# A change to a kernel

A Trainium2 kernel in raw Bass. Each change is traced through the code before it is run; then its result is given, and at the end why.

## The inputs

The reference program's inputs, by name, type and shape:

~~~text
x: float32 [16, 128, 256]
ctx_512: float32 [16, 128, 128]
itok_BxS2xS_0_7: int32 [16, 128, 128]
L0_attn_W_Q: float32 [16, 256, 64]
L0_attn_b_Q: float32 [16, 64]
L0_attn_W_K: float32 [16, 256, 64]
L0_attn_b_K: float32 [16, 64]
L0_attn_W_V: float32 [16, 256, 64]
L0_attn_b_V: float32 [16, 64]
L0_attn_W_O: float32 [16, 64, 256]
L0_attn_b_O: float32 [256]
L0_xattn_proj_in: float32 [8, 512, 256]
L0_xattn_proj_out: float32 [8, 256, 512]
L0_ffn_router_w: float32 [256, 16]
L0_ffn_wg_r: float32 [16, 256, 64]
L0_ffn_wu_r: float32 [16, 256, 64]
L0_ffn_wd_r: float32 [16, 64, 256]
L0_ffn_wg_s: float32 [2, 256, 128]
L0_ffn_wu_s: float32 [2, 256, 128]
L0_ffn_wd_s: float32 [2, 128, 256]
L1_attn_Wqkv: float32 [256, 768]
L1_attn_Wproj: float32 [256, 256]
L1_attn_bproj: float32 [256]
L1_xattn_Wq: float32 [256, 256]
L1_xattn_bq: float32 [256]
L1_xattn_Wk: float32 [128, 256]
L1_xattn_bk: float32 [256]
L1_xattn_Wv: float32 [128, 256]
L1_xattn_bv: float32 [256]
L1_xattn_Wo: float32 [256, 256]
L1_xattn_bo: float32 [256]
L1_ffn_gate_w: float32 [8, 256]
L1_ffn_gate_b: float32 [8]
L1_ffn_rms_w: float32 [8]
L1_ffn_w1: float32 [8, 256, 512]
L1_ffn_b1: float32 [8, 512]
L1_ffn_w2: float32 [8, 512, 256]
L1_ffn_b2: float32 [8, 256]
~~~

## The kernel

This version passes the check below. Parts that the changes do not touch are left out, as marked.

~~~python
import math
import concourse.bass as bass
from concourse import mybir
DT = mybir.dt
F32, F32R, BF16, I32 = DT.float32, DT.float32r, DT.bfloat16, DT.int32
ACT = mybir.ActivationFunctionType
ALU = mybir.AluOpType
AX = mybir.AxisListType
P = 128
B, S, D = 16, 128, 256
DC = D // P
GB = 4
NG = B // GB
GT = GB * S
H = 16
QH = 4
NQ = GB * H // QH
E_OUT, E_HID = 8, 512
HC = E_HID // P
R_N, R_MID, SH_HID = 16, 64, 256
# ... lines 21 to 25 left out
HD = 16
# ... lines 27 to 29 left out
class Region:
    def __init__(self, nc, start, size):
        self.nc, self.start, self.at, self.end = nc, start, start, start + size
    def place(self, name, shape, dt):
        size = 1
        for n in shape[1:]:
            size *= n
        size = (size * (2 if dt == BF16 else 4) + 31) // 32 * 32
        t = self.nc.alloc_sbuf_tensor_at(name, shape, dt, offset=self.at)
        self.at += size
        assert self.at <= self.end, (name, self.at - self.start)
        return t
    def again(self):
        return Region(self.nc, self.start, self.end - self.start)
class Stage:
    pass
def router_products(nc, out, xh, xl, w, n):
    both = [w[:, i, :, :].rearrange("p t n -> p (t n)") for i in range(DC)]
    nc.tensor.matmul(out, xh[0], both[0], start=True, stop=False)
    for i in range(DC):
        nc.tensor.matmul(out[:, 0:n], xl[i], w[:, i, 0, :], start=False, stop=False)
    return nc.tensor.matmul(out, xh[1], both[1], start=False, stop=True)
# ... lines 52 to 57 left out
def program(nc, x_in, ctxT_in, itokT_in, w_a1, w_e1i, w_e1o, w_ffn, w_a4, w_a5, w_e6i, w_e6o,
# ... lines 59 to 63 left out
    KB = 1024
    keep = Region(nc, base, 34 * KB)
    r3 = Region(nc, keep.end, 16 * KB)
    r1 = Region(nc, r3.end, 64 * KB)
    r2 = Region(nc, r1.end, nc.sbuf_usable_end - r1.end - 64)
# ... lines 69 to 76 left out
    gates = keep.place("gates", [P, B, E_OUT], F32)
    bq5 = keep.place("bq5", [P, DC], F32)
    rw = keep.place("rw", [P, DC, 2, R_N], F32R)
    gw = keep.place("gw", [P, DC, 2, E_OUT], F32R)
# ... lines 81 to 93 left out
    ps = nc.alloc_psum_tensor("ps", [P, 8, GT], F32)
    def pair(region, name, shape):
        return region.place(name + "_h", shape, F32R), region.place(name + "_l", shape, F32R)
    wA1 = pair(r1, "wA1", [P, 8 * RAW])
    r1b = r1.again()
    FU = (2 * DC + 2) * FC * P // 8
    wF = pair(r1b, "wF", [P, 8 * FU])
    r1c = r1.again()
    n_Qs = r1c.place("nQs", [P, PAIRS, GB, S], F32R)
    a5_at = r1c.at
    wA5 = pair(r1c, "wA5", [P, 1536])
    slots6 = [pair(r1c, f"w6_{i}", [P, 2 * RAW]) for i in range(2)]
    n_XB = r1c.place("nXB", [P, GB, D], F32)
    n_at = r2.end // 32 * 32 - 32 * KB - 2 * GB * H * ZW * 4
    n_end = Region(nc, n_at, r2.end - n_at)
# ... lines 109 to 111 left out
    wA4 = pair(r3, "wA4", [P, 2048])
# ... lines 113 to 118 left out
    b2rows = r3b.place("b2rows", [P, E_OUT, D], F32)
    b2sum = r3b.place("b2sum", [P, D], F32)
    ebase = r3b.place("ebase", [P, GB, E_OUT], F32)
    lgT = r3b.place("lgT", [P, 2, GT], F32)
# ... lines 123 to 154 left out
    wo4 = Region(nc, r3.start + (2048 + 1536) * 4, 2 * KB).place("wo4", [P, DC * D], F32)
    wo5 = Region(nc, a5_at + (1536 + 1024) * 4, 2 * KB).place("wo5", [P, DC * D], F32)
# ... lines 157 to 160 left out
    GW, WT, NGW, NP = 2, 2 * S, B // 2, 2 * B
    W = Stage()
# ... lines 163 to 170 left out
    W.XT = [pair(m, "wXT0", [P, DC, WT]), None]
    W.V[0] = m.place("wV0", [P, GW, H, 64], F32)
    m2_hidden_at = w_slot(1)
    m.at += 8 * KB
# ... lines 175 to 177 left out
    W.zT = pair(m, "wzT", [P, 8, S])
# ... lines 179 to 183 left out
    W.XT[1] = pair(m, "wXT1", [P, DC, WT])
    a1_raw = raw + [Region(nc, m2_hidden_at + 4 * i * KB, 4 * KB).place(f"a1raw{i + 2}", [P, RAW], F32) for i in range(6)]
    a1_loaded = raw_loaded + [sem(f"a1_loaded{i + 2}") for i in range(6)]
    W.s = signals("w", "g_full xt_hi g_evac bq_ready s_full s_max p_exp rec_done p_ready pt_full pt_ready z_full zt_hi zt_ready "
# ... lines 188 to 193 left out
    def w_of_step(p):
# ... lines 195 to 197 left out
        own, later = [("v", (G, j)) for j in range(4)], G + 1 < NGW
        q, key = ([(kind, (G + 1, j)) for j in range(4)] if later else [] for kind in "qk")
        if not later:
            return ([own[0:1], own[1:2], [], own[2:3]], [own[3:4], [], [], []], [[], [], [], []], [[], [], [], []])[k]
        return ([own[0:1], own[1:2], [("x", (G + 1, 0))], own[2:3]],
                [q[0:1], q[1:2], [], q[2:3]],
                [q[3:4], key[0:1], [], key[1:2]],
                [key[2:3], key[3:4], [], own[3:4]])[k]
# ... lines 206 to 219 left out
    def w_sync(sp):
        s = W.s
        for j in range(NG):
            if j >= 2:
                sp.wait_ge(s["gates_done"], (j - 1) * GB * E_OUT)
            load_ctx(sp, j, ctxg1[:, j % 2, :, :].rearrange("p b s -> p (b s)"), W.ctx_loaded[j % 2])
            sp.dma_start(itokg[:, j % 2, :, :].rearrange("p b s -> p (b s)"),
                         itokT_in[:, j * GT:(j + 1) * GT]).then_inc(W.ctx_loaded[j % 2], 16)
    def load_ctx(sp, g, to, done):
        sp.dma_start(to, ctxT_in[:, bass.ds(g * GT, GT)]).then_inc(done, 16)
    def w_pool(pool):
        s = W.s
        for p in range(NP + 6):
# ... lines 233 to 239 left out
            if 0 <= p - 1 < NP:
                pool.wait_ge(s["rec_done"], p)
                for half in range(2):
                    own = W.Pr[:, (p - 1) % 3, half, :, :]
                    scale = W.rec[:, (p - 1) % 3, half * QH:(half + 1) * QH]
                    nc.gpsimd.tensor_tensor(own, own, scale.unsqueeze(2).broadcast_to([P, QH, S]), ALU.mult).then_inc(s["p_ready"], 1)
# ... lines 246 to 249 left out
    def w_tensor(pe, after):
# ... lines 251 to 263 left out
        def project(G, kind, j):
            w, unit = (w_q, 0) if kind == "q" else (w_k, 2)
            xh, xl = W.XT[G % 2]
# ... lines 267 to 277 left out
        def project_v(G, j):
            b, half = divmod(j, 2)
            xh, xl = W.XT[G % 2]
# ... lines 281 to 373 left out
    def w_scalar(act, after):
        s = W.s
        def x_hi(G):
            F = w_fill(G, "x")
            act.wait_ge(s["g_full"], F + 1)
            nc.scalar.activation(W.XT[G % 2][0][:, :, :].rearrange("p a b -> p (a b)"), ps[:, WG0 + F % 2, :],
                                 ACT.Identity).then_inc(s["xt_hi"], 1)
# ... lines 381 to 388 left out
        def transposed_p(n):
            act.wait_ge(s["pt_full"], n + 1)
            nc.scalar.activation(W.PT[:, n % 2, :, :].rearrange("p a b -> p (a b)"), ps[:, WTB[n % 2], :],
                                 ACT.Identity).then_inc(s["pt_ready"], 1)
        def z_hi(p):
            act.wait_ge(s["z_full"], p + 1)
            nc.scalar.activation(W.zT[0][:, p % 2 * 4:p % 2 * 4 + 4, :].rearrange("p a b -> p (a b)"), ps[:, WZB, :],
                                 ACT.Identity).then_inc(s["zt_hi"], 1)
        x_hi(0)
        for k in A1_BY_ACT:
            act.wait_ge(a1_loaded[k], 16)
            nc.scalar.activation(wA1[0][:, k * RAW:(k + 1) * RAW], a1_raw[k][:, :], ACT.Identity).then_inc(split_act, 1)
# ... lines 401 to 420 left out
    def w_vector(v, link, split_first, extra, c2, after):
        s = W.s
        def fill(kind, i):
# ... lines 424 to 426 left out
            if kind == "x":
                v.wait_ge(s["xt_hi"], G + 1)
                xh, xl = (x[:, :, :].rearrange("p a b -> p (a b)") for x in W.XT[G % 2])
                last = nc.vector.tensor_tensor(xl, bank, xh.bitcast(F32), ALU.subtract)
            else:
# ... lines 432 to 440 left out
                else:
# ... lines 442 to 444 left out
                    last = nc.vector.tensor_tensor(W.V[G % 2][:, b, half * 8:(half + 1) * 8, :],
                                                   bank.rearrange("p (h e) -> p h e", h=8),
                                                   bv1[:, half * GT:(half + 1) * GT].rearrange("p (h e) -> p h e", h=8), ALU.add)
# ... lines 448 to 455 left out
        def z_lo(p):
            v.wait_ge(s["zt_hi"], p + 1)
            own = slice(p % 2 * 4, p % 2 * 4 + 4)
            nc.vector.tensor_tensor(W.zT[1][:, own, :].rearrange("p a b -> p (a b)"), ps[:, WZB, :],
                                    W.zT[0][:, own, :].rearrange("p a b -> p (a b)").bitcast(F32), ALU.subtract).then_inc(s["zt_ready"], 1)
        def gates_of(p, part):
# ... lines 462 to 465 left out
            for e in range(4 * u + 2 * part, 4 * u + 2 * part + 2):
                nc.vector.scalar_tensor_tensor(junk[:, :], itokg[:, j % 2, b % GB, :], float(e), ctxg1[:, j % 2, b % GB, :],
                                               ALU.is_equal, ALU.mult, accum_out=gates[:, b, e:e + 1]).then_inc(s["gates_done"], 1)
                v.wait_ge(s["gates_done"], b * E_OUT + e + 1)
# ... lines 470 to 517 left out
                fill(kind, i)
            for kind, i in w_following(p):
                if kind == "w":
                    split_unit(v, c2.first, i, cut(c2.slot0, i * RAW, RAW), RAW)
                elif kind == "x":
                    mix_transposed_x(v, c2, i)
                else:
                    after["u"](0, i)
        for b in range(B):
            if 2 * b + 5 >= NP + 5:
                norm_a(b)
                norm_b(b)
        v.wait_ge(s["x_done"], B)
    NU = 2 * NG * HC
    NG_STEPS = 13
    def mix_setup(tag, gelu, win, wout, first, pair0, per):
        c = Stage()
# ... lines 535 to 545 stand in the diff
            c.t1 = r3b.place(tag + "t1", [P, B], F32)
            c.t2 = r3b.place(tag + "t2", [P, B], F32)
            c.b1 = r3b.place(tag + "b1", [P, 2, HC], F32)
        else:
            c.slots = [pair(m, f"{tag}w{i}", [P, 2 * RAW]) for i in range(2)]
            c.slot0 = [Region(nc, r1.start + at * KB, 8 * KB).place(f"{tag}w{at}", [P, 2 * RAW], F32R) for at in (8, 40)]
        c.end, c.n = m.at, [0]
        c.s = signals(tag, "g_full xt_hi g_evac u_full hi_ready lo_ready d_full comb_done ln_var rstd_ready x_done "
                           "logits lt_taken lg_back lg_taken ex_ready step b1_ready b2_step half_full")
        return c
    M2 = mix_setup("m2", False, w_e1i, w_e1o, U_E0, U_PAIR, 6)
    M6 = mix_setup("m6", True, w_e6i, w_e6o, U_E6, U_PAIR6, 4)
    def load_unit(sp, base, k, src, ncols):
        sp.wait_ge(prep_done, base + (k - 1))
        sp.dma_start(raw[k % 2][:, 0:ncols], src).then_inc(raw_loaded[k % 2], 16)
    def split_unit(v, base, k, w, ncols, on=nc.vector, quarter=None, whole=None):
        v.wait_ge(raw_loaded[k % 2], (base + (k - k % 2)) * 8 + 16)
# ... lines 563 to 568 left out
        if whole is not None:
# ... lines 570 to 583 left out
    def mix_sync(sp, c):
        with sp.Fori(0, E_OUT // 2) as i:
            base = i * c.per + c.pair0
            odd, even = i * 2 + 1, (i * 2 + 2) % E_OUT
            load_unit(sp, base, 0, c.win[bass.ds(odd, 1)].rearrange("a p n -> (a p) n"), RAW)
            load_unit(sp, base, 1, c.wout[bass.ds(odd, 1)].rearrange("a p n -> (a p) n"), RAW)
            if not c.gelu:
# ... lines 591 to 595 left out
    def mix_order(c):
        start = [] if c.gelu else [("d", 0), ("d", 1)]
        beside = {7: [("b", 1), ("g", (1, 0))], 9: [("g", (1, 1))], 13: [("g", (2, 2))], 17: [("g", (3, 2))]} if c.gelu else {}
        for u in range(M_EARLY, NU):
# ... lines 600 to 602 left out
            if c.gelu and u == 6:
                start.append(("l", NG - 1))
            start.append(("d", u - 2))
            if u == 5:
                start += [("x", 6), ("x", 7)]
            start += beside.get(u, [])
            if u % HC == 2 and u >= HC + 2 and (c.gelu or u != HC + 2):
                start.append(("c", u // HC - 1))
            elif u == 2 * HC and not c.gelu:
                start.append(("c", 0))
        return start
    def mix_x_bank(c, k):
        return 5 if c.gelu and k < M_EARLY_X else 4 + k % 2
    def mix_tensor_parts(pe, c):
        def transposed_x(k):
            g, ch = divmod(k, DC)
            if ch == 0:
                pe.wait_ge(*((N.s["x_done"], (NG + g + 1) * GB) if c.gelu else (W.s["x_done"], (g + 1) * GB)))
            if k < 2 and not c.gelu:
# ... lines 622 to 629 stand in the diff
            pe.wait_ge(c.s["g_evac"], k + (2 if c.gelu and k < M_EARLY_X else 1))
            for j in range(GB):
# ... lines 632 to 646 stand in the diff
                last = nc.tensor.transpose(ps[:, 5, j * 2 * E_OUT:(j + 1) * 2 * E_OUT],
                                           lgT[0:2 * E_OUT, j // GB, j % GB * S:(j % GB + 1) * S], ident[0:2 * E_OUT, 0:2 * E_OUT])
            last.then_inc(c.s["lg_back"], 1)
        def up(i, u):
            e2, r = divmod(u, NG * HC)
            g, ch = divmod(r, HC)
            first = type(i) is int
            if first and ch == 0 and e2 == 0:
                pe.wait_ge(c.s["g_evac"], (g + 1) * DC + 2)
            if first and u < 2 and not c.gelu:
                pe.wait_ge(W.s["p_exp"], 2 * NP - 1 + u)
            if first and u == 0:
                pe.wait_ge(prep_done, c.first + 1)
            elif r == 0:
                pe.wait_ge(prep_done, i * c.per + (c.pair0 + 2 * e2))
            slot = c.slot0 if first and e2 == 0 else c.slots[e2]
            wh, wl = (t[:, 0:RAW].rearrange("p (k n) -> p k n", k=DC) for t in slot)
# ... lines 664 to 670 stand in the diff
            q, ch = divmod(u, HC)
            if type(i) is int and u == 0:
                pe.wait_ge(prep_done, c.pair0)
            pe.wait_ge(c.s["lo_ready"], i * NU + u + 3)
            if ch == 0:
                pe.wait_ge(c.s["comb_done"], i * (2 * B) + GB * (q + 1))
            slot = c.slot0 if type(i) is int and e2 == 0 else c.slots[e2]
            wh, wl = (t[:, RAW:2 * RAW].rearrange("p (k n) -> p k n", k=HC) for t in slot)
            for j in range(GB):
                acc = ps[:, (2, 6)[q % 2] + j // 2, (j % 2) * D:(j % 2 + 1) * D]
                last = split3(nc, acc, c.hT[0][:, ch, j * S:(j + 1) * S], c.hT[1][:, ch, j * S:(j + 1) * S],
                              wh[:, ch, :], wl[:, ch, :], ch == 0 and j % 2 == 0, ch == HC - 1 and j % 2 == 1,
                              skip_group_check=True)
                if halves and j % 2 == 1:
                    last.then_inc(c.s["half_full"], 1)
            if ch == HC - 1 and not halves:
                last.then_inc(c.s["d_full"], 1)
        return {"x": transposed_x, "l": logits, "b": logits_back, "u": up, "d": down}
    def mix_tensor(pe, c, parts, between=None):
        for kind, k in mix_order(c):
            if kind in "xlb":
                parts[kind](k)
            elif kind in "ud":
                parts[kind](0, k)
        up, down = parts["u"], parts["d"]
        with pe.Fori(1, E_OUT // 2) as i:
            for u in range(NU):
# ... lines 698 to 706 stand in the diff
            e2, ch = u // (NG * HC), u % HC
            if c.gelu and u == 0:
                act.wait_ge(c.s["b1_ready"], i + 1)
            act.wait_ge(c.s["u_full"], i * NU + u + 1)
            if c.gelu:
                bias = c.b1[:, e2, ch:ch + 1]
                nc.scalar.activation(c.h32[:, u % 2, :], ps[:, u % 2, :], ACT.Gelu, bias=bias)
                nc.scalar.activation(c.hT[0][:, ch, :], ps[:, u % 2, :], ACT.Gelu, bias=bias).then_inc(c.s["hi_ready"], 1)
            else:
                nc.scalar.activation(c.hT[0][:, ch, :], ps[:, u % 2, :], ACT.Relu).then_inc(c.s["hi_ready"], 1)
# ... lines 717 to 723 stand in the diff
        for kind, k in mix_order(c):
            if kind == "x":
                parts["x"](k)
            elif kind == "u":
                hidden(0, k)
        with act.Fori(1, E_OUT // 2) as i:
            for u in range(NU):
                hidden(i, u)
    def mix_pool(pool, c):
        if c.gelu:
            gate_root(pool, c, 1)
            pool.wait_ge(c.s["b2_step"], 4)
            pool.wait_ge(c.s["step"], NG_STEPS + 8)
            for g in range(2, NG):
                own = slice(g * GB, (g + 1) * GB)
                nc.gpsimd.tensor_tensor(c.ex[:, own, :], ebase[:, :, :], c.lg[:, own, :], ALU.pow).then_inc(c.s["ex_ready"], 1)
        groups = [slice(g * GB, (g + 1) * GB) for g in range(NG)]
        if c.gelu:
            groups[NG - 1:] = [slice(B - GB, B - 2), slice(B - 2, B)]
        for g, own in enumerate(groups):
            pool.wait_ge(c.s["ln_var"], g + 1)
            nc.gpsimd.tensor_tensor(rstd[:, own], veps[:, own], mhalf[:, own], ALU.pow).then_inc(c.s["rstd_ready"], 1)
    def gate_root(pool, c, half):
        own = slice(half * 8, half * 8 + 8)
        pool.wait_ge(c.s["step"], half * NG_STEPS + 4)
        nc.gpsimd.tensor_tensor(c.t2[:, own], c.t1[:, own], mhalf[:, own], ALU.pow).then_inc(c.s["rstd_ready"], 1)
# ... lines 750 to 757 left out
    def copy_logits(v, c, g):
        v.wait_ge(c.s["logits"], g + 1)
        nc.vector.tensor_copy(lgT[0:2 * E_OUT, g % 2, :], ps[0:2 * E_OUT, 5, :]).then_inc(c.s["lt_taken"], 1)
    def take_logits(v, c, half):
        v.wait_ge(c.s["lg_back"], half + 1)
        nc.vector.reduce_sum(c.ex[:, half * 8:half * 8 + 8, :],
                             ps[:, 5, 0:2 * GB * 2 * E_OUT].rearrange("p (b t e) -> p b e t", b=2 * GB, t=2), AX.X).then_inc(c.s["lg_taken"], 1)
    def gate_scale(v, c, at, part):
# ... lines 766 to 770 left out
        own = slice(at * GB, (at + 1) * GB) if part == 2 and at >= 2 else slice(at * 8, at * 8 + 8)
        lg, ex, t1, t2 = c.lg[:, own, :], c.ex[:, own, :], c.t1[:, own], c.t2[:, own]
        n_own = own.stop - own.start
        def over(t):
            return t.unsqueeze(2).broadcast_to([P, n_own, E_OUT])
        def across(row):
            return row.unsqueeze(1).broadcast_to([P, n_own, row.shape[1]])
        if part == 0:
# ... lines 779 to 783 left out
            step(nc.vector.tensor_scalar(t1, t1, 1.0 / E_OUT, 2.0 ** -23, ALU.mult, ALU.add))
        elif part == 1:
            v.wait_ge(c.s["rstd_ready"], half + 1)
            step(nc.vector.tensor_tensor(lg, lg, over(t2), ALU.mult))
            step(nc.vector.tensor_tensor(lg, lg, across(row_rms), ALU.mult))
            step(nc.vector.reduce_max(t1, lg, AX.X))
            step(nc.vector.tensor_tensor(lg, lg, over(t1), ALU.subtract))
            assert c.n[0] == half * NG_STEPS + 8
        else:
            v.wait_ge(c.s["ex_ready"], at if at >= 2 else 1)
            step(nc.vector.reduce_sum(t1, ex, AX.X))
            step(nc.vector.reciprocal(t2, t1))
            step(nc.vector.tensor_scalar(t1, t2, 1e-6, None, ALU.add))
            step(nc.vector.reciprocal(t1, t1))
            step(nc.vector.tensor_tensor(ng[:, own], t1, t2, ALU.mult))
    def mix_vector_start(v, c):
        v.sem_inc(c.s["g_evac"], 2)
        v.sem_inc(c.s["lo_ready"], 2)
        v.sem_inc(c.s["comb_done"], (1 if c.gelu else 2) * GB)
# ... lines 803 to 809 stand in the diff
            nc.vector.tensor_scalar(c.b1[:, :, :].rearrange("p a b -> p (a b)"), col_b1[:, bass.ds(i * (2 * HC), 2 * HC)],
                                    1.0, None, ALU.mult).then_inc(c.s["b1_ready"], 1)
    def mix_vector_parts(v, c):
        def hidden(i, u):
            ch = u % HC
            v.wait_ge(c.s["hi_ready"], i * NU + u + 1)
            if c.gelu:
                last = nc.vector.tensor_tensor(c.hT[1][:, ch, :], c.h32[:, u % 2, :], c.hT[0][:, ch, :].bitcast(F32), ALU.subtract)
            else:
                last = nc.vector.scalar_tensor_tensor(c.hT[1][:, ch, :], ps[:, u % 2, :], 0.0,
                                                      c.hT[0][:, ch, :].bitcast(F32), ALU.max, ALU.subtract)
            last.then_inc(c.s["lo_ready"], 1)
        def weights(i, u):
            base = i * c.per + c.pair0
            if u in (3, 5):
                k = (u - 3) // 2
                split_unit(v, base, k, cut(c.slots[1], k * RAW, RAW), RAW)
            if u in (8, 12) and not c.gelu:
# ... lines 828 to 833 left out
    def mix_vector(v, c, parts, beside=None, between=None):
# ... lines 835 to 843 left out
        def combine(i, q):
            e2, g = divmod(q, NG)
            if c.gelu and type(i) is int and i == 0 and e2 == 1:
                add_biases(g)
            v.wait_ge(c.s["d_full"], i * (2 * NG) + q + 1)
            for j in range(GB):
                t = g * GB + j
                gate = ng[:, t:t + 1] if c.gelu else gates[:, t, bass.ds(i * 2 + e2, 1)]
                acc = ps[:, (2, 6)[q % 2] + j // 2, (j % 2) * D:(j % 2 + 1) * D]
                nc.vector.scalar_tensor_tensor(X[:, t, :], acc, gate, X[:, t, :], ALU.mult, ALU.add).then_inc(c.s["comb_done"], 1)
        def stats_of(g):
            seqs = range(g * GB, (g + 1) * GB)
            v.wait_ge(c.s["comb_done"], (E_OUT - 1) * B + (g + 1) * GB + 2 * GB)
            for t in seqs:
                n[0] += 1
                nc.vector.bn_stats(stats[:, t, :], X[:, t, :]).then_inc(c.s["step"], 1)
            v.wait_ge(c.s["step"], n[0])
            for t in seqs:
                n[0] += 1
                nc.vector.bn_aggr(mv[:, t, :], stats[:, t, :]).then_inc(c.s["step"], 1)
            v.wait_ge(c.s["step"], n[0])
            own = slice(g * GB, (g + 1) * GB)
            nc.vector.tensor_scalar(veps[:, own].unsqueeze(2), mv[:, own, 1:2], LN_EPS, None, ALU.add).then_inc(c.s["ln_var"], 1)
        def normalise(g):
            v.wait_ge(c.s["rstd_ready"], g + (3 if c.gelu else 1))
            for t in range(g * GB, (g + 1) * GB):
                nc.vector.tensor_scalar(X[:, t, :], X[:, t, :], mv[:, t, 0:1], rstd[:, t:t + 1],
                                        ALU.subtract, ALU.mult).then_inc(c.s["x_done"], 1)
        for kind, k in mix_order(c):
# ... lines 873 to 883 left out
            elif kind == "c":
                combine(0, k)
        if c.gelu:
            add_biases(NG - 1)
        if beside:
            beside()
        with v.Fori(1, E_OUT // 2 - 1) as i:
            mix_biases(c, i)
            for u in range(NU):
                hidden(i, u)
                if u % HC == 2:
                    combine(i, u // HC - 1)
                weights(i, u)
        i = E_OUT // 2 - 1
        mix_biases(c, i)
        for u in range(NU):
            hidden(i, u)
            q = u // HC - 1
            if u % HC == 2:
                combine(i, q)
                if q >= NG:
                    stats_of(q - NG)
# ... lines 906 to 920 stand in the diff
            v.wait_ge(c.s["half_full"], h + 1)
            for j, t in enumerate(of_half(h)):
                nc.vector.scalar_tensor_tensor(X[:, t, :], ps[:, 6 + h, j * D:(j + 1) * D], ng[:, t:t + 1], X[:, t, :],
                                               ALU.mult, ALU.add).then_inc(c.s["comb_done"], 1)
        def stats_half(h):
            v.wait_ge(c.s["comb_done"], E_OUT * B - GB + 2 * (h + 1) + 2 * GB)
            for t in of_half(h):
                n[0] += 1
                nc.vector.bn_stats(stats[:, t, :], X[:, t, :]).then_inc(c.s["step"], 1)
            v.wait_ge(c.s["step"], n[0])
            for t in of_half(h):
                n[0] += 1
                nc.vector.bn_aggr(mv[:, t, :], stats[:, t, :]).then_inc(c.s["step"], 1)
            v.wait_ge(c.s["step"], n[0])
            own = slice(of_half(h).start, of_half(h).stop)
            nc.vector.tensor_scalar(veps[:, own].unsqueeze(2), mv[:, own, 1:2], LN_EPS, None, ALU.add).then_inc(c.s["ln_var"], 1)
        def normalise_half(h):
# ... lines 938 to 950 left out
    F3.XT = pair(m, "f3XT", [P, DC, GT])
    F3.gs = m.place("f3gs", [P, 2, GT], F32)
    F3.tt = m.place("f3tt", [P, 2, GT], F32)
    F3.h32 = m.place("f3h32", [P, 2, GT], F32)
    F3.combT = m.place("f3combT", [P, GT], F32R)
# ... lines 956 to 962 left out
    F3.hT = pair(m, "f3hT", [P, 3, GT])
    F3.r = m.place("f3r", [P, GB, D], F32)
    m2 = Region(nc, M2.end, r2.end - M2.end)
    F3.sel32 = m2.place("f3sel32", [P, FC - SC, P], F32)
    F3.sel = r1b.place("f3sel", [P, FC - SC, P], F32R)
    F3.s = signals("f3", "xs_loaded xt_hi g_full g_evac soft_exp comb_ready gu_full sg_ready t_done hi_ready h_ready "
# ... lines 969 to 1010 left out
    def ffn_last(g):
        return type(g) is int and g == NG - 1
# ... lines 1013 to 1016 left out
    def ffn_sync(sp):
        s = F3.s
        with sp.Fori(1, NG) as g:
            sp.wait_ge(s["xt_hi"], g * DC + C1)
# ... lines 1021 to 1038 left out
    def ffn_tensor_x(pe):
# ... lines 1040 to 1043 left out
        def transposed_x(g, ch):
            src = X if type(g) is int and g in (-1, NG - 1) else F3.Xs
            if src is F3.Xs:
# ... lines 1047 to 1056 left out
    def ffn_tensor(pe, first_keys, first_queries):
# ... lines 1058 to 1061 left out
        def up(g, c):
            pe.wait_ge(s["sg_ready"], g * FC + c + 1)
            pe.wait_ge(s["t_done"], g * FC + c + 1)
            for part in range(2):
                at = (part * FC + c) * P
                for k in range(DC):
                    last = split3(nc, ps[:, 2 * part + c % 2, :], wgu[0][:, k, at:at + P], wgu[1][:, k, at:at + P],
                                  F3.XT[0][:, k, :], F3.XT[1][:, k, :], k == 0, k == DC - 1)
# ... lines 1070 to 1077 left out
        def down(g, c):
            pe.wait_ge(s["h_ready"], g * FC + c + 1 + C1)
            if c == 0:
                pe.wait_ge(s["r_done"], g * GB + C1)
            for j in range(GB):
                acc = ps[:, 6 + j // 2, (j % 2) * D:(j % 2 + 1) * D]
                last = split3(nc, acc, F3.hT[0][:, c % 3, j * S:(j + 1) * S], F3.hT[1][:, c % 3, j * S:(j + 1) * S],
                              wd[0][:, c, :], wd[1][:, c, :], c == 0 and j % 2 == 0, c == FC - 1 and j % 2 == 1,
                              skip_group_check=True)
            if c == FC - 1:
                last.then_inc(s["d_full"], 1)
        def logits(g):
            bank = g_fill(g, FL)
            pe.wait_ge(s["g_evac"], ffn_evac(g, -1))
            for j in range(GB):
                xh, xl = ([x[:, i, j * S:(j + 1) * S] for i in range(DC)] for x in F3.XT)
# ... lines 1094 to 1101 left out
        def steps(g, order):
            for kind, c in order:
                if kind == "x":
                    transposed_x(g, c)
                elif kind == "l":
                    logits(g)
# ... lines 1108 to 1113 left out
                elif kind == "d":
                    down(g, c)
# ... lines 1116 to 1121 left out
    def ffn_scalar(act):
        s = F3.s
        act.sem_inc(s["sg_ready"], 2)
        act.sem_inc(s["xt_hi"], C1)
        def transposed_x(g, ch):
            act.wait_ge(s["g_full"], ffn_full(g, ffn_x(g, ch)))
            to = N.XT0 if ffn_last(g) else F3.XT
            nc.scalar.activation(to[0][:, ch, :], ps[:, 4 + ch % 2, :], ACT.Identity).then_inc(s["xt_hi"], 1)
        def steps(g, order):
            for kind, c in order:
# ... lines 1132 to 1139 left out
                elif kind == "h":
# ... lines 1141 to 1144 left out
                    nc.scalar.activation(F3.hT[0][:, c % 3, :], F3.h32[:, c % 2, :], ACT.Identity).then_inc(s["hi_ready"], 1)
                elif kind in ("nk evac", "nq evac"):
                    n_hi_qk(act, 0, kind[1], c)
        for ch in range(DC):
# ... lines 1149 to 1153 left out
    def ffn_transposed_x(v, g, ch):
        s = F3.s
        v.wait_ge(s["xt_hi"], (g + 1) * DC + ch + 1 + C1)
        to = N.XT0 if ffn_last(g) else F3.XT
# ... lines 1158 to 1161 left out
        v.sem_inc(s["g_evac"], 2)
# ... lines 1163 to 1172 left out
    def ffn_vector(v, link, of_mixture, following):
# ... lines 1174 to 1176 left out
        def logits(g):
# ... lines 1178 to 1181 left out
            nc.vector.tensor_tensor(F3.lg[:, :, :], F3.comb[:, :, :], over(F3.t1[:, :], R_N), ALU.subtract).then_inc(s["g_evac"], 1)
# ... lines 1183 to 1207 left out
                nc.vector.tensor_tensor(F3.h32[:, c % 2, :], F3.tt[:, c % 2, :], ps[:, 4 + c % 2, :], ALU.mult).then_inc(s["g_evac"], 1)
# ... lines 1209 to 1214 left out
            nc.vector.tensor_tensor(lo, src, hi.bitcast(F32), ALU.subtract).then_inc(s["g_evac"], 1)
# ... lines 1216 to 1234 left out
            nc.vector.tensor_scalar(veps[:, 0:GB].unsqueeze(2), mv[:, 0:GB, 1:2], LN_EPS, None, ALU.add).then_inc(s["ln_var"], 1)
        def norm(g):
            v.wait_ge(s["rstd_ready"], g + 1)
            for j in range(GB):
                nc.vector.tensor_scalar(X[:, g * GB + j, :], sums_of(g)[:, j, :], mv[:, j, 0:1], rstd[:, j:j + 1],
                                        ALU.subtract, ALU.mult).then_inc(s["x_done"], 1)
            v.wait_ge(s["x_done"], (g + 1) * GB)
        def steps(g, order):
            if type(g) is not int:
                link.begin(g, 1, F_LINKS)
            for kind, c in order:
                if kind == "x":
                    ffn_transposed_x(v, g, c)
                    if ffn_last(g) and c == DC - 1:
                        following()
                elif kind in ("nk evac", "nq evac"):
# ... lines 1251 to 1266 stand in the diff
                        n, at = (768, k * 768) if k < 2 else (256, 1536 + (k - 2) * 256)
                        split_unit(v, U_A4, k, cut(wA4, at, n), n, quarter=(D, k + 1) if k < 2 else None, whole=None if k < 2 else wo4[:, (k - 2) * D:(k - 1) * D])
                elif kind == "c":
                    gates_transposed(g)
                elif kind == "h":
                    v.wait_ge(s["hi_ready"], g * FC + c + 1)
                    nc.vector.tensor_tensor(F3.hT[1][:, c % 3, :], F3.h32[:, c % 2, :], F3.hT[0][:, c % 3, :].bitcast(F32),
                                            ALU.subtract).then_inc(s["h_ready"], 1)
                elif kind == "m":
                    norm_stats(g - 1)
                elif kind == "n":
                    norm(g - 1)
            if type(g) is not int:
                link.end(NG - 1)
        ffn_groups(v, steps)
        def last_residual(j):
# ... lines 1283 to 1289 left out
    NGG = 2 * NG
    NQUADS, NSEQS = NGG * NQ, NGG * GB
# ... lines 1292 to 1294 left out
    N = Stage()
    m = r2.again()
    nQc_h = m.place("nQc_h", [P, DC, GT], F32R)
    N.XT = F3.XT
    m.at += 2 * DC * GT * 4
    N.Qc = nQc_h, m.place("nQc_l", [P, DC, GT], F32R)
    N.Kc = pair(m, "nKc", [P, DC, GT])
    N.CT = pair(m, "nCT", [P, GT])
    N.ctxg = m.place("nctxg", [P, GT], F32)
    m.at = r2.start + 32 * KB
    N.r = m.place("nr", [P, 2, D], F32)
    N.z = m.place("nz", [P, 2, D], F32)
    N.zT = m.place("nzT", [P, 2, DC, S], F32)
    N.rec = m.place("nrec", [P, H], F32)
    N.zr = m.place("nzr", [P, 4, S], F32)
    N.PT = m.place("nPT", [P, 2, QH, S], F32)
    N.XT0 = pair(Region(nc, m.at, 8 * KB), "nXT0", [P, DC, GT])
    N.Kc0 = pair(Region(nc, keep.start + B * D * 4, 8 * KB), "nKc0", [P, DC, GT])
    f_last = Region(nc, r1.start + 8 * FU * 4, 4 * KB).place("f3last", [P, GB, D], F32)
    N.Pr = m.place("nPr", [P, 4, QH, S], F32)
    assert m.at <= n_at
    N.V, N.Km, N.Qs, N.XB = n_V, n_Km, n_Qs, n_XB
    N.s = signals("n", "g_full g_evac xt_hi qk_hi ct_hi ct_ready ctx_loaded s_full s_max p_ready pt_full pt_even pt_odd z_full "
                       "z_zeroed zr_ready zb_full rec_done z_ready zt_full zt_ready eps_added o_full r_done xb_ready ln_var rstd_ready x_done")
    N.q_laid = [sem(f"n_q_laid{j}") for j in range(2)]
    N.k_laid = [sem(f"n_k_laid{j}") for j in range(2)]
# ... lines 1321 to 1338 left out
    def n_seq(kind, n, lag):
        return [(kind, (n - lag) // 4)] if (n - lag) % 4 == 0 and 0 <= (n - lag) // 4 < NSEQS else []
    N_STEPS = NQUADS + 17
    def n_order():
        order = list(n_fills(0).values())
        for n in range(N_STEPS):
            order += n_quad("s", n) + n_seq("zt", n, 9) + n_quad("t", n, 2) + n_quad("pv", n, 3)
            order += n_seq("zb", n, 7) + n_seq("o", n, 10) + n_fill_of(n) + n_following(n)
        return order
    def n_order_scalar():
        order = list(n_fills(0).values())
        for n in range(N_STEPS):
            order += n_quad("t", n, 2) + n_quad("s", n)
            order += ([("me", 0)] if n == NQUADS - NQ + M_E_AT else []) + (n_following(n, 1) if n >= NQUADS else [])
            order += n_seq("ze", n, 5) + n_seq("zt", n, 8) + n_fill_of(n) + (n_following(n, 1) if n < NQUADS else [])
        return order
    def n_order_vector():
        order = list(n_fills(0).values())
        for n in range(N_STEPS):
            later = n_following(n - 1, 1)
            shared = [f for f in later if f[0] in ("mx", "ml")]
            order += n_quad("s", n) + shared + n_seq("zn", n, 8) + n_quad("t", n, 2)
            order += n_seq("nb", n, 16) + n_seq("ns", n, 14) + n_seq("na", n, 11)
            order += n_fill_of(n - 1) + [f for f in later if f not in shared] + ([("fs", 0)] if n == 2 else []) + ([("fn", 0)] if n == 4 else [])
        return order
    def n_order_pool():
        order = []
        for n in range(N_STEPS):
# ... lines 1367 to 1379 stand in the diff
    def n_taken(f):
        kind, i = f
        if kind == "zb":
            return N.s["z_ready"], i + 1
        return N.s["g_evac"], n_filled(i[0], {"x": 0, "k": NK, "q": NQF, "v": NV}[kind] + i[1])
    def n_x(G):
        return N.XT0 if G == 0 else N.XT
    def n_keys(G):
        return N.Kc0 if G == 0 else N.Kc
    def n_sync(sp, beside):
        s = N.s
        def lay(to, j, own, c, x, done):
            seqs, tok = slice(2 * j, 2 * j + 2), slice(2 * j * S, (2 * j + 2) * S)
            sp.dma_start(to[own, :, seqs, :].rearrange("e p b s -> e p (b s)").bitcast(F32),
                         c[:, x, tok].bitcast(F32)).then_inc(done[j], 16)
        def lay_keys(G, j, *only):
            for x in only or range(2):
                for t in range(3):
                    own = slice(HD * (3 * x + t), HD * (3 * x + t + 1))
                    lay(N.Km[:, :, x, :, :], j, own, n_keys(G)[t // 2], x, N.k_laid)
        def lay_queries(j, *only):
            for x in only or range(2):
                for t in range(3):
                    own = slice(HD * (3 * x + t), HD * (3 * x + t + 1))
                    lay(N.Qs[:, :, :, :], j, own, N.Qc[t % 2], x, N.q_laid)
# ... lines 1405 to 1433 left out
    def n_pool(pool, beside):
# ... lines 1435 to 1457 left out
        for kind, i in n_order_pool():
# ... lines 1459 to 1465 left out
            elif kind == "na" and i % GB == GB - 1 and i + 1 < NSEQS:
# ... lines 1467 to 1475 left out
    def n_projections(pe):
        s = N.s
        def g_fill(*f):
            F = n_place[f]
            if F >= 2:
                pe.wait_ge(*n_taken(n_ring[F - 2]))
# ... lines 1482 to 1503 left out
    def n_tensor(pe, after, projections):
# ... lines 1505 to 1525 left out
        def scores(n):
# ... lines 1527 to 1535 left out
            if c.mask is not None:
                nc.tensor.matmul(bank, identb[:, :], c.mask[:, :, :].rearrange("p a b -> p (a b)"), start=True, stop=False)
            for i in range(2):
                p = 2 * q + i
                last = nc.tensor.matmul(bank[:, i * 2 * S:(i + 1) * 2 * S], N.Qs[0:ROWS, p, b, :],
                                        N.Km[0:ROWS, p, :, b, :],
                                        start=c.mask is None, stop=c.mask is None or i == 1)
# ... lines 1543 to 1565 left out
        def back_z(B):
            pe.wait_ge(s["zr_ready"], B + 1)
            if ("zb", B) in n_place:
                bank = g_fill("zb", B)
            else:
                pe.wait_ge(s["g_evac"], n_filled(NGG - 1, NF - 1))
                pe.wait_ge(s["z_ready"], B)
                bank = n_bank(("zb", B))
# ... lines 1574 to 1576 left out
        def transpose_z(B):
            pe.wait_ge(s["z_ready"], B + 1)
# ... lines 1579 to 1592 left out
        for kind, i in n_order():
# ... lines 1594 to 1613 left out
            elif kind == "zb":
# ... lines 1615 to 1629 left out
    def n_hi(act, kind, i, out, signal, **bias):
        act.wait_ge(N.s["g_full"], n_filled(i[0], {"x": 0, "k": NK, "q": NQF}[kind] + i[1]))
        nc.scalar.activation(out, n_bank((kind, i)), ACT.Identity, **bias).then_inc(signal, 1)
    def n_hi_qk(act, G, kind, ch):
# ... lines 1634 to 1639 left out
        bias = {} if b_col is None else {"bias": b_col[:, ch:ch + 1]}
        to = (n_keys(G) if kind == "k" else N.Qc)[0]
        n_hi(act, kind, (G, ch), to[:, ch, :], N.s["qk_hi"], **bias)
    def n_scalar(act, after):
        s = N.s
        def transposed_p(n):
            act.wait_ge(s["pt_full"], n + 1)
            nc.scalar.activation(N.PT[:, n % 2, :, :].rearrange("p a b -> p (a b)"), ps[:, TB[n % 2], :],
                                 ACT.Identity).then_inc(s["pt_odd"], 1)
        for kind, i in n_order_scalar():
            if kind == "me":
                act.wait_ge(M6.s["step"], 8)
                nc.scalar.activation(M6.ex[:, 0:8, :], M6.lg[:, 0:8, :], ACT.Exp, scale=2.0).then_inc(M6.s["ex_ready"], 1)
            elif kind == "x":
                if i[0] > 0:
                    n_hi(act, kind, i, N.XT[0][:, i[1], :], s["xt_hi"])
            elif kind in ("k", "q"):
                if i[0] > 0:
                    n_hi_qk(act, i[0], kind, i[1])
            elif kind == "t":
                if i % 2:
                    transposed_p(i)
            elif kind == "s":
                act.wait_ge(s["s_max"], i + 1)
                for j in range(QH):
                    last = nc.scalar.activation(N.Pr[:, i % 4, j, :], ps[:, SB[i % 2], j * S:(j + 1) * S], ACT.Exp,
# ... lines 1666 to 1672 stand in the diff
                        act.wait_ge(N.q_laid[j], NGG * LAID)
                        act.sem_inc(waited_act, 1)
                after["x"](i)
            elif kind == "mu":
                after["u"](0, i)
            elif kind == "ze":
                act.wait_ge(s["z_full"], i + 1)
                if i > 0:
                    act.wait_ge(s["zb_full"], i)
                nc.scalar.activation(N.zr[:, :, :].rearrange("p a b -> p (a b)"), ps[:, ZB5, :],
                                     ACT.Identity).then_inc(s["zr_ready"], 1)
            elif kind == "zt":
                act.wait_ge(s["zt_full"], i + 1)
                nc.scalar.activation(N.zT[:, i % 2, :, :].rearrange("p a b -> p (a b)"), ps[:, EB, 0:D],
                                     ACT.Identity).then_inc(s["zt_ready"], 1)
    def n_lo_x(v, G, ch):
        s = N.s
        v.wait_ge(s["xt_hi"], G * DC + ch + 1)
        nc.vector.tensor_tensor(N.XT[1][:, ch, :], n_bank(("x", (G, ch))), N.XT[0][:, ch, :].bitcast(F32),
                                ALU.subtract).then_inc(s["g_evac"], 1)
    def n_lo_qk(v, G, kind, ch):
# ... lines 1694 to 1699 left out
        if b_col is None:
# ... lines 1701 to 1705 left out
    def n_vector(v, link, of_ffn, c6, after):
        s = N.s
        def value(G, b):
# ... lines 1709 to 1712 left out
            if c.bv is None:
# ... lines 1714 to 1717 left out
        def normalised(B):
            zz = n_bank(("zb", B)).rearrange("p (h e) -> p h e", h=H)
# ... lines 1720 to 1722 left out
            nc.vector.tensor_tensor(N.z[:, B % 2, :].rearrange("p (h e) -> p h e", h=H), zz[:, :, 0:HD],
                                    N.rec[:, :].unsqueeze(2).broadcast_to([P, H, HD]), ALU.mult).then_inc(s["z_ready"], 1)
# ... lines 1725 to 1802 left out
    with block as block:
        @block.sync
        def _(sp):
            def load_x(g):
                own = slice(g * GB, (g + 1) * GB)
                sp.dma_start(X[:, own, :], x_in[own].rearrange("b s d -> s b d")).then_inc(x_loaded[g], 16)
# ... lines 1809 to 1850 left out
            for own in [slice(g * GB, (g + 1) * GB) for g in range(NG - 1)] + [slice(B - GB, B - 2), slice(B - 2, B)]:
                sp.wait_ge(M6.s["x_done"], own.stop)
                sp.dma_start(out[own].rearrange("b s d -> s b d"), X[:, own, :]).then_inc(out_stored, 16)
# ... lines 1854 to 1910 left out
        def _(v):
            link = Link(v)
            def constants():
                nc.vector.tensor_scalar(bq5[:, :], col_bq5, 1 / 4.0, None, ALU.mult).then_inc(consts_dve, 1)
                both = ((rw, col_rw[:, 0:DC * R_N].rearrange("p (k n) -> p k n", k=DC)),
                        (gw, col_rw[:, DC * R_N:].rearrange("p (k n) -> p k n", k=DC)))
                for w, col in both:
                    nc.vector.tensor_copy(w[:, :, 0, :], col).then_inc(consts_dve, 1)
                v.wait_ge(consts_dve, 5)
                for w, col in both:
# ... lines 1921 to 1953 left out
            of_mixture = mix_vector(v, M2, m2, lambda: (ffn_selector(v), ffn_vector_start(v)), lambda ch: ffn_vector_begin(v, ch))
            def start_n():
                v.wait_ge(F3.s["g_evac"], ffn_evac(NG - 1, ffn_x(NG - 1, DC - 1)))
                for name in ("g_full", "xt_hi", "g_evac"):
                    v.sem_inc(N.s[name], DC)
            of_ffn = ffn_vector(v, link, of_mixture, start_n)
# ... lines 1960 to 1966 left out
def kernel(**inputs):
# ... lines 1968 to 1992 left out
    down = [a[f"L0_ffn_wd_{n}"].reshape(-1, 256) for n in "sr"]
    x["w_ffn"] = np.concatenate([chunked(np.concatenate(gu, 1)), chunked(np.concatenate(down, 0))], 1)
# ... lines 1995 to 2018 left out
~~~

## The check

Each version is built for the chip and then run in the instruction-level simulator with its race detector on. The run must end, and the outputs must be finite and agree with the reference within bounds. A version can fail by a data race, a semaphore race, a deadlock, NaN or inf, wrong values, a read of memory that it has not written, or a refusal by the build. The simulator fills memory that was never written with NaN and refuses most reads of bytes that still belong to an earlier tile. The race detector takes semaphore waits and drains, with what follows from them, as order. Queue order serves between TensorE's matmuls and transposes, except in the row-tile case below; on another engine it does not order a compute instruction's write after an earlier compute instruction's read, whatever the distance. It also counts as data races, when nothing orders them, two engines on one PSUM bank and 32-partition quadrant, reads included; two matmuls from different row tiles of one tiling mode into one bank and quadrant; and two Pool instructions in which different Q7 cores both read or both write the same 16 partitions, the cores being counted from each operand's start partition. A wait on an engine's compute instruction covers its earlier compute instructions. Most reads of SBUF or PSUM bytes last written under another tensor's name are refused, padding included.

## Change 1, to the kernel above

~~~diff
--- before.py
+++ after.py
@@ -535,11 +535,14 @@
         c.gelu, c.win, c.wout = gelu, win, wout
         c.first, c.pair0, c.per = first, pair0, per
         m = r2.again()
-        c.XT = pair(m, tag + "XT", [P, NG, DC, GT])
+        own = pair(m, tag + "XT", [P, NG, DC, GT])
+        c.XT = [[x[:, g, :, :] for g in range(NG)] for x in own]
         m.at = n_km_at if gelu else m2_hidden_at
         c.hT = pair(m, tag + "hT", [P, HC, GT])
         if gelu:
             c.slots, c.slot0 = slots6, slots6[0]
+            for x, x0 in zip(c.XT, pair(Region(nc, a5_at, 8 * KB), tag + "XT0", [P, DC, GT])):
+                x[0] = x0[:, :, :]
             c.h32 = m.place(tag + "h32", [P, 2, GT], F32)
             c.lg = r3b.place(tag + "lg", [P, B, E_OUT], F32)
             c.ex = r3b.place(tag + "ex", [P, B, E_OUT], F32)
@@ -622,8 +625,10 @@
                 pe.wait_ge(W.s["g_evac"], w_fill(NGW - 1, "v", 2 + k) + 1)
             if c.gelu and k == 0:
                 pe.wait_ge(N.s["g_evac"], n_filled(NGG - 1, NF - 1))
-                pe.wait_ge(N.s["z_ready"], NSEQS - GB)
-            if c.gelu and k == 4:
+                pe.wait_ge(N.s["z_ready"], NSEQS - GB - 1)
+            if c.gelu and k == 2:
+                pe.wait_ge(c.s["lt_taken"], 1)
+            elif c.gelu and k == 4:
                 pe.wait_ge(c.s["lg_taken"], 1)
             elif c.gelu and k == 7:
                 pe.wait_ge(c.s["lt_taken"], NG - 1)
@@ -632,15 +637,15 @@
                 last = nc.tensor.transpose(ps[:, mix_x_bank(c, k), j * S:(j + 1) * S], X[:, g * GB + j, ch * P:(ch + 1) * P], ident[:, :])
             last.then_inc(c.s["g_full"], 1)
         def logits(g):
-            pe.wait_ge(c.s["g_evac"], max(g + 1, 2) * DC + 2)
+            pe.wait_ge(c.s["g_evac"], (g + 1) * DC + 2)
             if g == 1:
                 pe.wait_ge(c.s["lt_taken"], 1)
             both = [gw[:, i, :, :].rearrange("p t e -> p (t e)") for i in range(DC)]
             rows_hl, rows_h = ps[0:2 * E_OUT, 5, :], ps[0:E_OUT, 5, :]
-            nc.tensor.matmul(rows_hl, both[0], c.XT[0][:, g, 0, :], start=True, stop=False)
+            nc.tensor.matmul(rows_hl, both[0], c.XT[0][g][:, 0, :], start=True, stop=False)
             for i in range(DC):
-                nc.tensor.matmul(rows_h, gw[:, i, 0, :], c.XT[1][:, g, i, :], start=False, stop=False)
-            nc.tensor.matmul(rows_hl, both[1], c.XT[0][:, g, 1, :], start=False, stop=True).then_inc(c.s["logits"], 1)
+                nc.tensor.matmul(rows_h, gw[:, i, 0, :], c.XT[1][g][:, i, :], start=False, stop=False)
+            nc.tensor.matmul(rows_hl, both[1], c.XT[0][g][:, 1, :], start=False, stop=True).then_inc(c.s["logits"], 1)
         def logits_back(half):
             pe.wait_ge(c.s["lt_taken"], 2 * half + 2)
             for j in range(2 * GB):
@@ -664,7 +669,7 @@
             pe.wait_ge(c.s["lo_ready"], i * NU + u + 1)
             for k in range(DC):
                 last = split3(nc, ps[:, u % 2, :], wh[:, k, ch * P:(ch + 1) * P], wl[:, k, ch * P:(ch + 1) * P],
-                              c.XT[0][:, g, k, :], c.XT[1][:, g, k, :], k == 0, k == DC - 1)
+                              c.XT[0][g][:, k, :], c.XT[1][g][:, k, :], k == 0, k == DC - 1)
             last.then_inc(c.s["u_full"], 1)
         def down(i, u, halves=False):
             e2 = u // (NG * HC) % 2
@@ -698,9 +703,9 @@
                 up(i, u)
                 down(i, u - 2)
         i = E_OUT // 2
-        down(i, -2)
         if between:
             between()
+        down(i, -2)
         down(i, -1, halves=c.gelu)
     def mix_scalar_parts(act, c):
         def hidden(i, u):
@@ -717,7 +722,7 @@
         def transposed_x(k):
             g, ch = divmod(k, DC)
             act.wait_ge(c.s["g_full"], k + 1)
-            nc.scalar.activation(c.XT[0][:, g, ch, :], ps[:, mix_x_bank(c, k), :], ACT.Identity).then_inc(c.s["xt_hi"], 1)
+            nc.scalar.activation(c.XT[0][g][:, ch, :], ps[:, mix_x_bank(c, k), :], ACT.Identity).then_inc(c.s["xt_hi"], 1)
         return {"x": transposed_x, "u": hidden}
     def mix_scalar(act, c, parts):
         hidden = parts["u"]
@@ -803,7 +808,7 @@
     def mix_transposed_x(v, c, k):
         g, ch = divmod(k, DC)
         v.wait_ge(c.s["xt_hi"], k + 1)
-        nc.vector.tensor_tensor(c.XT[1][:, g, ch, :], ps[:, mix_x_bank(c, k), :], c.XT[0][:, g, ch, :].bitcast(F32),
+        nc.vector.tensor_tensor(c.XT[1][g][:, ch, :], ps[:, mix_x_bank(c, k), :], c.XT[0][g][:, ch, :].bitcast(F32),
                                 ALU.subtract).then_inc(c.s["g_evac"], 1)
     def mix_biases(c, i):
         if c.gelu:
@@ -906,15 +911,18 @@
             if u % HC == 3 and q >= NG:
                 if between and u == NU - 1:
                     between(0)
-                normalise(q - NG)
+                    between(1)
+                else:
+                    normalise(q - NG)
             weights(i, u)
         if not c.gelu:
-            between(1)
-            combine(i, 2 * NG - 1)
+            def last_combine():
+                normalise(NG - 2)
+                combine(E_OUT // 2 - 1, 2 * NG - 1)
             def last_norm():
                 normalise(NG - 1)
                 v.wait_ge(c.s["x_done"], B)
-            return lambda: stats_of(NG - 1), last_norm
+            return last_combine, lambda: stats_of(NG - 1), last_norm
         def of_half(h):
             return range(B - GB + 2 * h, B - GB + 2 * h + 2)
         def combine_half(h):
@@ -1251,16 +1259,18 @@
                     n_lo_qk(v, 0, kind[1], c)
                 elif kind == "l":
                     logits(g)
+                    if type(g) is int and g == 0:
+                        of_mixture[0]()
                 elif kind == "a":
                     residual(g - 1)
                 elif kind == "r":
                     router(g)
                     if type(g) is int and g == 0:
-                        of_mixture[0]()
+                        of_mixture[1]()
                 elif kind == "t":
                     product(g, c)
                     if type(g) is int and g == 0 and c == 1:
-                        of_mixture[1]()
+                        of_mixture[2]()
                         v.sem_inc(stage_done, 1)
                     if type(g) is int and g == 0 and 4 <= c < 8:
                         k = c - 4
@@ -1367,13 +1377,13 @@
             order += n_quad("s", n) + n_seq("na", n, 11) + n_seq("ns", n, 14)
             order += [("mg", 0)] if n == NQUADS - NQ + M_G_AT[0] + 1 else []
         return order
-    M_X_AT, M_L_AT, M_U_AT, M_D_AT = (6, 7, 8, 9, 14, 15), (10, 11, 16), (16, 17, 18, 19), (20, 21)
-    M_B_AT, M_G_AT, M_E_AT = (12,), (12, 13, 17), 16
+    M_X_AT, M_L_AT, M_U_AT, M_D_AT = (2, 4, 7, 9, 15, 16), (6, 11, 17), (16, 17, 18, 19), (20, 21)
+    M_B_AT, M_G_AT, M_E_AT = (13,), (13, 14, 17), 17
     def n_following(n, later=0):
         k = n - (NQUADS - NQ)
         order = [("m" + kind, at.index(k)) for kind, at in (("b", M_B_AT), ("x", M_X_AT), ("l", M_L_AT), ("d", M_D_AT), ("g", M_G_AT)) if k in at]
         return order + ([("mu", M_U_AT.index(k - later))] if k - later in M_U_AT else [])
-    n_ring = [f for f in n_order() if f[0] in ("x", "k", "q", "v") or f[0] == "zb" and f[1] < NSEQS - GB]
+    n_ring = [f for f in n_order() if f[0] in ("x", "k", "q", "v") or f[0] == "zb" and f[1] < NSEQS - GB - 1]
     n_place = {f: F for F, f in enumerate(n_ring)}
     def n_bank(f):
         return ps[:, G0 + (n_place[f] % 2 if f in n_place else 0), :]
@@ -1666,7 +1676,7 @@
                                                 bias=negm[:, i % 4, j:j + 1])
                 last.then_inc(s["p_ready"], 1)
             elif kind == "mx":
-                if i == 0:
+                if i == DC:
                     for j in range(2):
                         act.wait_ge(N.k_laid[j], NGG * LAID)
                         act.sem_inc(waited_act, 1)
~~~

### Trace

**Step 1. The diff, hunk by hunk.**
1. `mix_setup`: `c.XT` becomes lists of per-group views; for M6 group 0 moves to `m6XT0`, 8 KiB at `a5_at`.
2. M6 `transposed_x`: `z_ready` wait drops from NSEQS-GB to NSEQS-GB-1; new `lt_taken` wait at k == 2.
3. `logits`: `g_evac` wait becomes (g+1)*DC+2; new indexing.
4. `up`: new indexing.
5. PE `mix_tensor` tail: `between()` precedes `down(i, -2)`.
6. ACT and DVE `transposed_x`: indexing.
7. `mix_vector` tail: `between(1)` moves into the loop, `normalise(2)` and `combine(3, 7)` become a returned `last_combine`.
8. `ffn_vector`: three callbacks, at "l", "r" and product 1.
9. Schedules `M_*_AT`; `n_ring` loses one more zb.
10. ACT: the `k_laid`/`q_laid` waits move from i == 0 to i == DC.

**Step 2. Is `m6XT0` legal and in free bytes?**
Each half is 2*512*4 = 4096 bytes, so the pair fills 8192 exactly and `assert self.at <= self.end` holds. `wA5` is two halves of 6144 bytes from `a5_at`. XT0 covers all of the high half and 2048 bytes of the low one. `wo5` starts at (1536+1024)*4 = 10240, so the output weights still in use are untouched. `slots6` begins at 12288, so it is untouched too.

**Step 3. Are `wA5`'s readers finished before XT0 is written?**
Transpose k = 0 waits `pe.wait_ge(N.s["g_evac"], n_filled(NGG - 1, NF - 1))`, after every projection. ACT writes XT0 high only after `g_full`, which PE posts after those matmuls. DVE writes the low half after `xt_hi`. Both halves are written for ch 0 and 1, under the new name, before `logits(0)` (`g_evac` 4) and `up` (also 4). Each operand is still an SBUF view with partitions in dim 0. That part closes.

**Step 4. Is it safe for group 0 to skip the `k_laid`/`q_laid` waits?**
The M6 XT area at the start of `r2` overlays `nQc`, N.XT, `nKc` and CT. The old group 0 bytes there are no longer written. The first write into it is group 1, k = 2 = DC, and ACT waits the four lay semaphores immediately before `after["x"](2)`. DVE's low write follows `xt_hi`. The condition moved with the first writer.

**Step 5. Bank 5 around the earlier x0.**
NGG = 8, NQ = 16, NQUADS = 128, NSEQS = 32, NQUADS-NQ = 112. zb(B) is issued at n = 4B+7: zb 26 at 111, zb 27 at 115, zb 28 at 119. x0 now runs at 114. The ring holds zb 0 to 26, and x0 waits `z_ready` 27 plus all fill evacuations, so no ring reader of either G bank remains.
zb 27 is outside the ring: `back_z` waits all `g_evac`, then `z_ready` 27, and `n_bank` gives G0+0. DVE's `normalised` takes the same `n_bank`. The next non-ring zb, 28, waits `z_ready` 28. If G0 is 4, as x's bank 5 beside zb's `G0 + 0` suggests, x keeps bank 5 alone. The value of G0 and `M_EARLY_X` are left out.

**Step 6. Can PE wait on itself at n = 114?**
Could a fill of group 7 be issued after 114? `n_fills` and `n_fill_of` are left out, so the last fill step cannot be confirmed. Printed order places `n_fill_of(n)` before `n_following(n)`. For zb 26, `zn` is at DVE step 112, so that wait is met. `x_done` 20 comes from `nb` of seq 19 at 92. No cycle shows in the printed lines.

**Step 7. The early M6 sequence, with numbers.**
- x0: PE 114, ACT end of 114, DVE 115 (`shared`, after s 115). x1 at 116 needs `g_evac` 3, given at DVE 115.
- ACT step 116 has zt(27) before x1; zt(27) needs PE's zt at 117, which needs `z_ready` 28 from DVE 116. PE's 117 starts with scores and zt and does not need x1. DVE's mx1 at 117 follows. No cycle.
- l0 at 118 needs `g_evac` 4, from DVE 117. The old max(...,2) demanded x3, which is now later, so dropping it is required. Bank 5 has been read by ACT and DVE by then.
- x2 at 119 overwrites bank 5 after `lt_taken` 1, from DVE 119's copy, which needs only PE's l0 and scores 119.
- x3 at 121 needs 5, from DVE 120. l1 at 123 needs 6, from DVE 122. b0 at 125 needs `lt_taken` 2, from DVE 124.
- x4 at 127 needs `lg_taken` 1; `mg` 0 is at DVE 126, after b0. The line that calls `take_logits` is left out.
- x5 at 128: ACT takes it before its zt there, DVE at 129. l2 at PE 129 needs 8, and PE's zt at 129 precedes it.

**Step 8. The gate chain.**
DVE runs part 0 at 126; Pool's `mg` is at M_G_AT[0]+1, also 126, and waits `step` 4. Part 1 is at DVE 127 after `rstd_ready` 1. ACT's `me` at 129 waits `step` 8, and DVE's part 2 at 130 waits `ex_ready` 1. Each producer precedes its consumer without a loop.

**Step 9. u0 beside the moved x's.**
`mu` 0 stays at PE 128. `up(0,0)` waits `g_evac` 4, long met, and reads XT0. Groups 1 to 3 wait (g+1)*DC+2, hence both chunks. `hT` over Km keeps its schedule.

**Step 10. M2's tail on PE.**
FFN transposes go to banks `4 + ch % 2`. `down(4,-2)` and `down(4,-1)` have q = -1, so they write banks 6 and 7; no overlap. Does F3.XT damage what the downs read? N.XT follows a 4 KiB nQc_h at `r2`'s start, so F3.XT appears to lie inside M2's XT, whose last reader `up(3,31)` precedes `between()`. The downs read `hT` and weight slots, and `down(-1)` ran after the FFN transposes in the old order too. X group 0 was normalised at u = 23.

**Step 11. M2's tail on DVE.**
At u = 31, q = 6: `between(0)`, `between(1)`, and no normalise. `stats_of(2)` ran at u = 30. At "l" of group 0, `normalise(2)` waits `rstd_ready` 3, already started by Pool. `combine(3,7)` waits `d_full` 32, which PE posts before its FFN logits. `stats_of(3)` waits 112+16+8 = 136; combines give 32*4+8 = 136. Then `last_norm` waits `x_done` B. For M6 `between` is absent on this path, so the `else` normalises as before.

**Step 12. Can FFN overwrite banks 6 and 7 before the delayed combine?**
`down(0,0)` waits `h_ready` from DVE's "h" step, which follows products, router and the "l" callback in DVE order. A wait on a DVE compute instruction covers DVE's earlier compute instructions. FFN `up` uses banks 0 to 3, whose `combine(3,6)` preceded `between`. The PSUM page of the Trainium skill asks for ordering by bank and quadrant, and `pe.wait_ge(s["h_ready"], ...)` supplies it.

**Step 13. Weighing.**
No fault follows from the printed lines. The riskiest new access is XT0 over `wA5`, closed by the `g_evac` wait on all fills at k = 0. What remains is the left-out fill schedule, where a fill after step 114 would deadlock, and any unseen use of the old `c.XT` shape. The forecast is a pass.

Verdict before the run: it passes the check (chance of passing: 79 in 100).

### Result

The version passed the check. It also gave the right result on a Trainium2 chip.

## Why change 1 passed

A near version failed with a data race:

~~~text
PsumBankConflict: PSUM bank conflict (core 0): DVE READ(ps) and the earlier PE WRITE(ps) both use PSUM bank 5, partitions 0-31, and nothing orders them: the earlier instruction is PE instruction #7512 and engine DVE is only synchronized with PE instructions through #7496.
Prior Instruction I-8913 :  PE Matmult out=[dt.float32@ps_set+2944:[[4096, 128], [1, 128]]] in=[dt.float32@ident_52_set:[[128, 128], [1, 128]], dt.float32@X_49_set+1792:[[4096, 128], [1, 128]]] start_tensor_calc=True stop_tensor_calc=True is_transpose=True tile_size=(128, 128) tile_position=(0, 0)  update:S[m6_g_full]++1
[cut]
~~~

From that version to this one:

~~~diff
--- before.py
+++ after.py
@@ -627,5 +627,7 @@
                 pe.wait_ge(N.s["g_evac"], n_filled(NGG - 1, NF - 1))
                 pe.wait_ge(N.s["z_ready"], NSEQS - GB - 1)
-            if c.gelu and k == 4:
+            if c.gelu and k == 2:
+                pe.wait_ge(c.s["lt_taken"], 1)
+            elif c.gelu and k == 4:
                 pe.wait_ge(c.s["lg_taken"], 1)
             elif c.gelu and k == 7:
~~~

The easiest place to break is PSUM bank 5 between `logits(0)` and transpose k = 2. The old schedule put x0 to x3 at 118 to 121 and l0 at 122. The next transpose, x4, waited `lg_taken`. Now l0 is at 118 and x2 at 119.

At k = 2 the `g_evac` wait asks for 2 + 2 = 4, which x1's evacuation on DVE already supplies before l0. It says nothing of `copy_logits(0)`, which reads `ps[0:2 * E_OUT, 5, :]` after `logits` reaches 1. The added `pe.wait_ge(c.s["lt_taken"], 1)` does. x3 then waits `g_evac` 5, and x4 waits `lg_taken`.

The near version lacks that wait. Its PE write at `ps_set+2944` is 2560 + 384: bank 5, j = 3. Its input `X_49_set+1792` is sequence 7, ch 0, hence k = 2. The DVE read is likely `copy_logits(0)`; the message does not name its line. DVE knew PE only through #7496, the last matmul of scores 119.

The deciding rule, that two engines on one bank and quadrant must be ordered, comes from the check. The Trainium skill's PSUM page agrees and calls the collision a hardware error on trn2.

The trace in hindsight. The forecast was right. Step 7 decided it: "x2 at 119 overwrites bank 5 after `lt_taken` 1, from DVE 119's copy". That is the line whose absence fails the near version, though step 13 ranked another access as riskiest. 

Steps 5, 6, 7, 10 and 12 rested partly on left-out lines: G0, `M_EARLY_X`, the fill schedule, the call of `take_logits`, the order of the FFN steps and the start of F3's region. The near message confirms bank 5 for k = 2. The pass settles step 6's doubt: no deadlock arose from fills after 114.

To carry over. When a schedule change moves a PSUM bank's next write ahead of an older read, check that the writer's wait counts that reader; an evacuation count of earlier fills does not cover a separate copy from the same bank.
